# A change to a kernel

A Trainium2 kernel in raw Bass. Each change is traced through the code before it is run; then its result is given, and at the end why.

## The inputs

From the reference program:

~~~python
kernel_name = 'mk_macaron_d1_jaxref_r8_44e826'
~~~

The reference program's inputs, by name, type and shape:

~~~text
L0_attn_x: float32 [1, 2048, 128]
L0_attn_Wq: float32 [128, 128]
L0_attn_bq: float32 [128]
L0_attn_Wk: float32 [128, 128]
L0_attn_bk: float32 [128]
L0_attn_Wv: float32 [128, 128]
L0_attn_bv: float32 [128]
L0_attn_Wo: float32 [128, 128]
L0_attn_bo: float32 [128]
L0_ffn_ln1_w: float32 [128]
L0_ffn_ln2_w: float32 [128]
L0_ffn_wq: float32 [128, 128]
L0_ffn_wk: float32 [128, 64]
L0_ffn_wv: float32 [128, 64]
L0_ffn_wo: float32 [128, 128]
L0_ffn_router_w: float32 [128, 8]
L0_ffn_w_gate: float32 [8, 128, 448]
L0_ffn_w_up: float32 [8, 128, 448]
L0_ffn_w_down: float32 [8, 448, 128]
~~~

## The kernel

This version passes the check below. Parts that the changes do not touch are left out, as marked.

~~~python
import numpy as np
import concourse.bass as bass
from concourse import mybir
# ... lines 4 to 9 stand in the diff
T, D = 2048, 128
TT = T // 128
H, HD = 16, 8
HPG = 4
NG = H // HPG
CH = 512
NC = T // CH
TPC = CH // 128
KROWS = 96
GUARD = 9 * HD
E, M = 8, 448
MC, MR = 4, 112
NLAYER = 3
SCALE = float(1.0 / np.sqrt(np.float32(HD)))
MASKED = -1e30
ONES = float(np.array([0x3F803F80], np.uint32).view(np.float32)[0])
# ... lines 26 to 29 left out
TOPK = 2
NSLOT = (TOPK * T + E * 127) // 128
NK = TOPK * TT
# ... lines 33 to 37 left out
def core_schedule():
# ... lines 39 to 56 left out
    operands = [0.0, 0.0] + [float("inf")] * (NG - 2)
# ... lines 58 to 141 left out
def macaron_kernel(nc, x_in, w5, b4, vecs, wo_w, rope, router, w_gate, w_up, w_down, out):
    def sb(name, shape, dt=F32):
        return nc.alloc_sbuf_tensor(name, shape, dt)
    xs = sb("xs", [128, TT, D])
    x1 = sb("x1", [128, TT, D])
    hT = sb("hT", [128, T])
    qa = sb("qa", [128, 2, HPG, T], BF16)
    ka = sb("ka", [128, 2, HPG, T], BF16)
    vv = sb("vv", [128, TT, H, HD + 1])
    probs = sb("probs", [128, 2, HPG, CH])
    rtab = probs[:, :, :, :].rearrange("p a h t -> p a (h t)")
    onat = sb("onat", [128, TT, D])
    arena = sb("arena", [128, 11 * CH])
    hn = onat
    def tmp(n):
        return arena[:, n * CH:(n + 1) * CH]
    otf = sb("otf", [128, 2, CH])
    rec = sb("rec", [128, 2, CH])
    w5s = otf[:, :, :].rearrange("p a t -> p (a t)")[:, 0:5 * D].rearrange("p (w d) -> p w d", w=5)
    b4s = sb("b4s", [128, 7])
    vbc = sb("vbc", [128, 2, D])
    wos = sb("wos", [128, D + 1])
    rts = sb("rts", [128, E])
    wgs = sb("wgs", [128, E, M])
# ... lines 166 to 175 stand in the diff
    column = sb("column", [128, 128])
# ... lines 177 to 184 stand in the diff
    ones = sb("ones", [128, 128])
    kstep = sb("kstep", [128, TT])
    jstep = sb("jstep", [128, NSLOT])
    before = sb("before", [128, E, E])
    inti = sb("inti", [128, NSLOT + TT + NK + 128], I32)
    rw = sb("rw", [128, NSLOT * E])
    cnt = sb("cnt", [128, 4, E])
    posf = sb("posf", [128, TOPK, TT])
    posi = sb("posi", [128, TOPK, TT], I32)
# ... lines 194 to 198 left out
    revi = sb("revi", [128, E], mybir.dt.int32)
    rev = sb("rev", [128, E])
# ... lines 201 to 205 left out
    m3 = arena[0:16, CH:CH + MD * 3 * 64].bitcast(BF16).rearrange("p (j l t) -> p j l t", j=MD, l=3)
    mr = arena[0:16, 0:128]
    rden = sb("rden", [128, TPC, HPG, 1])
    gw = rec[:, :, :].rearrange("p a (b t e) -> p (a b) t e", t=TT, e=E)
    gs = sb("gs", [128, 6, TT])
    ps = nc.alloc_psum_tensor("ps", [128, 8, CH], F32)
    pflat = probs[:, :, :, :].rearrange("p a h t -> p (a h t)")
    sgb = [pflat[:, i * CH:i * CH + M] for i in (0, 1)]
    acb = [pflat[:, i * CH:i * CH + M] for i in (2, 3)]
    atb = [pflat[0:MR, i * CH:(i + 1) * CH].rearrange("p (c t) -> p c t", c=MC) for i in (4, 5)]
    qsplit = nc.dram_tensor("qsplit", [3, 128, T], BF16, kind="Internal").ap()
    ksplit = nc.dram_tensor("ksplit", [5, 128, T], BF16, kind="Internal").ap()
    guard = nc.dram_tensor("guard", [MD, 3, 16, 128], BF16, kind="Internal").ap()
    tokens = nc.dram_tensor("tokens", [T, D], F32, kind="Internal").ap()
    results = nc.dram_tensor("results", [TOPK * T, D], F32, kind="Internal").ap()
    weights_loaded = nc.alloc_semaphore("weights_loaded")
    sems = []
    def sem(name):
        s = nc.alloc_semaphore(name)
        sems.append(s)
        return s
# ... lines 227 to 229 left out
    pool_s = sem("pool_s")
# ... lines 231 to 265 left out
    output_normalised = sem("output_normalised")
    dve_core_s = sem("dve_core_s")
    dve_router_s = sem("dve_router_s")
    residual_added = sem("residual_added")
    squares_ready = sem("squares_ready")
    squares_done = sem("squares_done")
    root_ready = sem("root_ready")
    h2_ready = sem("h2_ready")
# ... lines 274 to 281 stand in the diff
    places_ready = sem("places_ready")
    slots_ready = sem("slots_ready")
    tokens_stored = sem("tokens_stored")
    tile_turned = sem("tile_turned")
    tile_copied = sem("tile_copied")
    gate_up_ready = sem("gate_up_ready")
    silu_ready = sem("silu_ready")
    act_ready = sem("act_ready")
    act_turned = sem("act_turned")
    act_copied = sem("act_copied")
    down_ready = sem("down_ready")
    out_copied = sem("out_copied")
    tile_loaded = [sem(f"tile_loaded{k}") for k in range(XR)]
    results_stored = [sem(f"results_stored{k}") for k in range(OR)]
# ... lines 296 to 301 stand in the diff
    all_sems = range(min(s.num for s in sems), max(s.num for s in sems) + 1)
    assert len(all_sems) == len(sems)
    chunks, events, _ = core_schedule()
    def group_end(g):
        return HPG * sum(TPC * (c + 1) for gg, c in chunks if gg <= g)
    pbuf = [arena[:, 8 * CH:11 * CH][:, k * 3 * CH // 2:(k + 1) * 3 * CH // 2] for k in (0, 1)]
    pbuf.append(rec[:, :, :].rearrange("p a t -> p (a t)")[:, 0:3 * CH // 2])
    spare = x1[:, :, :].rearrange("p t d -> p (t d)")
# ... lines 310 to 318 left out
    def load_operands(sp, g, cols, done):
        b, heads, rows = g % 2, slice(g * HPG, (g + 1) * HPG), 3 * HD
        for r in range(3):
            for src, at, dst in ((qsplit, 0, qa), (ksplit, r * HD, ka)):
                sp.dma_start(dst[r * rows:(r + 1) * rows, b, :, cols],
                             src.rearrange("l (i h) t -> (l i) h t", h=H)[at:at + rows, heads, cols]
# ... lines 325 to 329 left out
    with nc.Block() as block:
        @block.sync
        def _(sp):
            for c in range(NC):
                rows = slice(TPC * c, TPC * (c + 1))
                sp.dma_start(xs[:, rows, :], x_in[c * CH:(c + 1) * CH, :].rearrange("(t p) d -> p t d", p=128)
# ... lines 336 to 340 left out
        def _(pool):
            pool.memset(key_guard(1), ONES).then_inc(pool_s, 1)
            pool.wait_ge(pool_s, 1)
            n = 1
            for tile, value in ((identf, 0.0), (identb, 0.0), (mask_rows, 0.0)):
                pool.memset(tile[:, :], value).then_inc(pool_s, 1)
                n += 1
# ... lines 348 to 360 stand in the diff
            pool.affine_select(out=below[:, :], in_=below[:, :], compare_op=ALU.is_ge, fill=1.0,
                               base=0, pattern=[[-1, 128]], channel_multiplier=1).then_inc(const_ready, 1)
            pool.affine_select(out=before[:, :, :], in_=before[:, :, :], compare_op=ALU.is_ge, fill=1.0,
                               base=0, pattern=[[-1, E], [1, E]], channel_multiplier=0).then_inc(const_ready, 1)
            pool.tensor_copy(jstep[:, :], inti[:, 0:NSLOT]).then_inc(const_ready, 1)
            pool.tensor_copy(kstep[:, :], inti[:, NSLOT:NSLOT + TT]).then_inc(const_ready, 1)
            for tile in (identf, identb):
                pool.affine_select(out=tile[:, :], in_=tile[:, :], compare_op=ALU.not_equal, fill=1.0,
                                   base=0, pattern=[[-1, 128]], channel_multiplier=1).then_inc(const_ready, 1)
            pool.affine_select(out=mask_rows[:, :], in_=mask_rows[:, :], compare_op=ALU.is_ge, fill=MASKED,
                               base=0, pattern=[[-1, 128]], channel_multiplier=1).then_inc(const_ready, 1)
# ... lines 372 to 376 left out
        def _(dve):
            dve.memset(vv[:, :, :, :], 1.0).then_inc(dve_s, 1)
            dve.memset(key_guard(0), ONES).then_inc(dve_s, 1)
            for c in range(NC):
                dve.wait_ge(chunk_loaded[c], 16)
                for t in range(TPC * c, TPC * (c + 1)):
                    dve.bn_stats(stats[:, t, :], xs[:, t, :]).then_inc(stats_ready, 1)
# ... lines 384 to 388 left out
    with nc.Fori(0, NLAYER) as layer:
        with nc.Block() as block:
            @block.sync
            def _(sp):
                one = bass.ds(layer, 1)
                def load_table(c):
                    sp.dma_start(rtab[:, :, c * CH:(c + 1) * CH],
# ... lines 396 to 399 left out
                sp.dma_start(vbc[:, :, :].rearrange("p v d -> p (v d)"),
                             vecs[one].broadcast_to([128, 2 * D])).then_inc(vectors_loaded, 16)
# ... lines 402 to 419 left out
                bulk = [(rts[:, :], router), (wgs[:, :, :], w_gate.rearrange("e d m -> d e m")),
                        (wus[:, :, :], w_up.rearrange("e d m -> d e m")),
                        (wds[0:MR, :, :, :], w_down.rearrange("e (c p) d -> p e c d", p=MR))]
                for ev in events:
                    if ev[0] == "maxout":
# ... lines 425 to 435 left out
                        elif j == 1:
                            sp.wait_ge(guard_zeroed, 1)
                            load_operands(sp, 1, slice(0, T), group_loaded[1])
                        if BULK <= j < BULK + len(bulk):
                            dst, src = bulk[j - BULK]
                            with sp.If(layer == 0):
                                sp.dma_start(dst, src).then_inc(weights_loaded, 16)
                    elif ev[0] == "reload" and ev[1] + 2 < NG:
                        sp.wait_ge(guard_zeroed, ev[1] + 2)
                        load_operands(sp, ev[1] + 2, slice(0, T), group_loaded[ev[1] + 2])
# ... lines 446 to 450 left out
            def _(dve):
                n = [0]
                def link(ins):
                    n[0] += 1
                    ins.then_inc(dve_s, 1)
                    dve.wait_ge(dve_s, n[0])
                dve.tensor_scalar(rst[:, 0, :], mv[:, :, 1], LN_EPS, None, ALU.add)
                dve.tensor_scalar(rst[:, 1, :], mv[:, :, 1], b4s[:, C_MUL:C_MUL + 1], b4s[:, C_ADD:C_ADD + 1],
                                  ALU.mult, ALU.add).then_inc(variance_ready, 1)
                dve.wait_ge(roots_ready, 1)
                link(dve.reciprocal(rst[:, 0:2, :], rst[:, 2:4, :]))
                def norms(c):
                    for t in range(TPC * c, TPC * (c + 1)):
                        dve.tensor_scalar(hn[:, t, :], xs[:, t, :], mv[:, t, 0:1], rst[:, 1, t:t + 1],
                                          ALU.subtract, ALU.mult).then_inc(normed, 1)
                for c in range(NC):
                    norms(c)
                def remainder(i):
                    rotation, rest = terms(i)
                    dve.wait_ge(part0_ready, i + 1)
                    dve.tensor_tensor(rest, rotation, parts(i)[:, 0, :], ALU.subtract).then_inc(remainder_ready, 1)
                for i in range(2 * NC):
# ... lines 473 to 477 left out
                    for k in (0, 1):
                        dve.wait_ge(projected, 2 * i + k + 1)
                        dve.scalar_tensor_tensor(terms(i)[k], ps[:, 2 + 2 * which + k, :],
                                                 b4s[:, 2 * which + k:2 * which + k + 1], rtab[:, k, c * CH:(c + 1) * CH],
                                                 ALU.add, ALU.mult).then_inc(terms_ready, 1)
# ... lines 483 to 490 left out
                def link(ins):
                    n[0] += 1
                    ins.then_inc(dve_core_s, 1)
                    dve.wait_ge(dve_core_s, n[0])
                for ev in events:
# ... lines 496 to 500 left out
                    if kind == "rowmax":
# ... lines 502 to 504 left out
                        dve.tensor_reduce(mpart[:, j % MD, h0:h0 + some, qt, kc],
                                          ps[:, bank, 0:some * w].rearrange("p (h w) -> p h w", h=some),
                                          axis=AX.X, op=ALU.max).then_inc(filler_used, 1)
                        if final:
# ... lines 509 to 511 left out
                            dve.tensor_reduce(mx[:, j % MD, :], mpart[:, j % MD, :, :, 0:c + 1].rearrange("p h q c -> p (h q) c"), axis=AX.X,
                                              op=ALU.max, negate=True).then_inc(maxima_ready, 1)
                    elif kind == "maxout":
# ... lines 515 to 519 left out
                        dve.tensor_tensor(mr, src, m3[:, j % MD, 0, :], ALU.subtract).then_inc(filler_used, 1)
                        dve.wait_ge(filler_used, mi)
                        link(dve.tensor_copy(m3[:, j % MD, 1, :], mr))
                        dve.tensor_tensor(m3[:, j % MD, 2, :], mr, m3[:, j % MD, 1, :],
                                          ALU.subtract).then_inc(guard_split, 1)
                    elif kind == "normalise":
# ... lines 526 to 528 left out
                        link(dve.reciprocal(rden[:, :, :, :], turned[:, :, :, HD:HD + 1]))
                        dve.tensor_tensor(
                            onat[:, TPC * c:TPC * (c + 1), 32 * g:32 * g + 32].rearrange("p q (h i) -> p q h i", i=HD),
                            turned[:, :, :, 0:HD], rden[:, :, :, :].broadcast_to([128, TPC, HPG, HD]),
                            ALU.mult).then_inc(filler_used, 1)
                        dve.wait_ge(filler_used, mi)
                        dve.engine_nop().then_inc(output_normalised, 1)
                    elif kind == "turn":
                        c = ev[1]
                        dve.tensor_scalar(hT[:, c * CH:(c + 1) * CH], ps[:, bank, :], wos[:, D:D + 1], None,
                                          ALU.add).then_inc(filler_used, 1)
                    elif kind == "project":
                        c = ev[1]
                        rows = slice(TPC * c, TPC * (c + 1))
                        y = rec[:, 0, :].rearrange("p (t d) -> p t d", d=D)
                        dve.tensor_tensor(y, ps[:, bank, :].rearrange("p (t d) -> p t d", d=D),
                                          vbc[:, V_BO:V_BO + 1, :].broadcast_to([128, TPC, D]),
                                          ALU.add).then_inc(filler_used, 1)
# ... lines 547 to 549 left out
                        with dve.If(layer == 1):
                            dve.tensor_tensor(xs[:, rows, :], xs[:, rows, :], y, ALU.add).then_inc(residual_added, 1)
                            dve.wait_ge(residual_added, c + 1)
                            for t in range(TPC * c, TPC * (c + 1)):
                                dve.bn_stats(stats[:, t, :], xs[:, t, :]).then_inc(stats_ready, 1)
# ... lines 555 to 557 left out
                        with dve.If(layer != 1):
                            dve.tensor_tensor(x1[:, rows, :], x1[:, rows, :], y, ALU.add).then_inc(residual_added, 1)
                            dve.wait_ge(residual_added, c + 1)
                            for k in range(TPC):
                                t = TPC * c + k
                                dve.tensor_tensor_reduce(rec[:, 1, k * D:(k + 1) * D], x1[:, t, :], x1[:, t, :],
                                                         1.0, 0.0, ALU.mult, ALU.add, rst[:, 2, t:t + 1]
# ... lines 565 to 567 left out
            def _(pool):
                pool.memset(guard_rows(1), 0.0).then_inc(guard_zeroed, 1)
                pool.wait_ge(guard_zeroed, 1)
                def third(i):
                    pool.wait_ge(part1_ready, i + 1)
                    pool.tensor_tensor(parts(i)[:, 2, :], terms(i)[1], parts(i)[:, 1, :],
                                       ALU.subtract).then_inc(part2_ready, 1)
                for i in range(2 * NC):
                    rotation, other = terms(i)
                    pool.wait_ge(terms_ready, 2 * i + 2)
                    pool.tensor_tensor(rotation, rotation, other, ALU.add).then_inc(rotated, 1)
# ... lines 579 to 586 left out
                for t in range(TT):
                    pool.tensor_scalar(x1[:, t, :], xs[:, t, :], mv[:, t, 0:1], rst[:, 0, t:t + 1],
                                       ALU.subtract, ALU.mult).then_inc(x1_ready, 1)
                for ev in events:
                    if ev[0] == "scores":
                        _, s, j, kt, h = ev
                        if kt >= TPC * chunks[j][1] and h == HPG - 1:
                            pool.wait_ge(probs_ready, HPG * (s + 1))
                            own = probs[:, s % 2, :, 0:128]
                            pool.affine_select(out=own, in_=own, compare_op=ALU.is_ge, fill=0.0, base=0,
                                               pattern=[[0, HPG], [1, 128]], channel_multiplier=-1
# ... lines 598 to 604 left out
            def _(act):
                act.wait_ge(variance_ready, 1)
                act.activation(rst[:, 2:4, :], rst[:, 0:2, :], ACT.Sqrt).then_inc(roots_ready, 1)
                def second(i):
                    act.wait_ge(remainder_ready, i + 1)
                    act.activation(parts(i)[:, 1, :], terms(i)[1], ACT.Copy).then_inc(part1_ready, 1)
                def turned(c):
                    act.wait_ge(tokens_turned, c + 1)
                    act.activation(hT[:, c * CH:(c + 1) * CH], ps[:, c % 2, :], ACT.Copy,
                                   scale=b4s[:, C_LN1:C_LN1 + 1]).then_inc(tokens_copied, 1)
                turned(0)
                for c in range(NC):
                    if c + 1 < NC:
                        turned(c + 1)
                    for i in (2 * c, 2 * c + 1):
# ... lines 620 to 624 left out
                        act.activation(parts(i)[:, 0, :], terms(i)[0], ACT.Copy).then_inc(part0_ready, 1)
                    act.wait_ge(values_projected, c + 1)
                    act.activation(vv[:, TPC * c:TPC * (c + 1), :, 0:HD],
                                   ps[:, 6 + c % 2, :].rearrange("p (t h d) -> p t h d", t=TPC, h=H),
                                   ACT.Copy).then_inc(values_ready, 1)
                second(2 * NC - 2)
                second(2 * NC - 1)
                for ev in events:
                    if ev[0] == "scores":
# ... lines 634 to 640 left out
                        act.activation(probs[:, s % 2, h, 0:n], ps[:, u % SB, 0:n], ACT.Exp,
                                       scale=SCALE).then_inc(probs_ready, 1)
                    elif ev[0] == "evacuate":
# ... lines 644 to 647 left out
                        act.activation(otf[:, j % 2, :], ps[:, 6 + j % 2, :], ACT.Copy).then_inc(output_copied, 1)
            @block.tensor
            def _(pe):
                def turn_tokens(c):
                    for k in range(TPC):
# ... lines 653 to 656 left out
                        ins = pe.transpose(ps[:, c % 2, k * 128:(k + 1) * 128], hn[:, t, :], identf[:, :])
                    ins.then_inc(tokens_turned, 1)
                turn_tokens(0)
                for c in range(NC):
                    pe.wait_ge(tokens_copied, c + 1)
                    for w in range(4):
                        if c:
                            pe.wait_ge(terms_ready, 4 * (c - 1) + w + 1)
                        pe.matmul(ps[:, 2 + w, :], w5s[:, w, :], hT[:, c * CH:(c + 1) * CH],
# ... lines 666 to 670 left out
                    for k in range(TPC):
                        t = TPC * c + k
                        ins = pe.matmul(ps[:, 6 + c % 2, k * 128:(k + 1) * 128], hT[:, t * 128:(t + 1) * 128],
                                        w5s[:, W_V, :], start=True, stop=True)
                    ins.then_inc(values_projected, 1)
# ... lines 676 to 679 left out
                for ev in events:
# ... lines 681 to 686 left out
                    if kind == "rowmax":
# ... lines 688 to 695 left out
                        for k in range(some):
                            dst = ps[:, bank, k * n:(k + 1) * n]
                            ins = pe.matmul(dst, qa[0:KROWS, b, h0 + k, tile * 128:(tile + 1) * 128],
                                            ka[0:KROWS, b, h0 + k, kc * CH:kc * CH + n], start=True, stop=not diag)
                            if diag:
                                ins = pe.matmul(dst[:, n - 128:n], identb[:, :], mask_rows[:, :],
                                                start=False, stop=True)
                        ins.then_inc(filler_ready, 1)
# ... lines 704 to 707 left out
                    elif kind == "normalise":
                        j = ev[1]
                        pe.wait_ge(output_copied, j + 1)
                        for k in range(TPC):
                            ins = pe.transpose(ps[:, bank, k * 128:(k + 1) * 128],
                                               otf[:, j % 2, k * 128:(k + 1) * 128], identf[:, :])
                        ins.then_inc(filler_ready, 1)
                        written = mi
                    elif kind == "turn":
                        c = ev[1]
                        pe.wait_ge(filler_used, written)
                        for k in range(TPC):
                            ins = pe.transpose(ps[:, bank, k * 128:(k + 1) * 128], onat[:, TPC * c + k, :], identf[:, :])
                        ins.then_inc(filler_ready, 1)
                        written = mi
                    elif kind == "project":
                        c = ev[1]
                        pe.wait_ge(filler_used, written)
                        for k in range(TPC):
                            t = TPC * c + k
                            ins = pe.matmul(ps[:, bank, k * 128:(k + 1) * 128], hT[:, t * 128:(t + 1) * 128],
                                            wos[:, 0:D], start=True, stop=True)
                        ins.then_inc(filler_ready, 1)
# ... lines 731 to 745 left out
                    elif kind == "values":
# ... lines 747 to 752 left out
                        if kt == 0 and j >= 2:
                            pe.wait_ge(output_copied, j - 1)
                        for h in range(HPG):
                            ins = pe.matmul(ps[32 * h:32 * h + HD + 1, 6 + j % 2, q0:CH],
                                            vv[:, kt, g * HPG + h, :], probs[:, s % 2, h, 0:CH - q0],
                                            start=kt == 0, stop=kt == TPC * (c + 1) - 1)
                        ins.then_inc(values_weighted, 1)
        with nc.Block() as block:
# ... lines 761 to 766 stand in the diff
                        for k in range(TPC):
                            t = TPC * c + k
# ... lines 769 to 780 stand in the diff
                    pe.matmul(ps[:, 7, TT * E:2 * TT * E], ones[:, :], taken, start=True, stop=True).then_inc(ranks_ready, 1)
                    pe.wait_ge(moves_ready, 1)
# ... lines 783 to 790 stand in the diff
            def _(act):
                with act.If(layer != 1):
                    act.wait_ge(squares_ready, 1)
                    act.activation(rst[:, 2, :], rst[:, 2, :], ACT.Sqrt).then_inc(root_ready, 1)
# ... lines 795 to 802 stand in the diff
                    n = [0]
                    def link(ins):
                        n[0] += 1
                        ins.then_inc(dve_router_s, 1)
                        dve.wait_ge(dve_router_s, n[0])
                    dve.tensor_scalar(rst[:, 2, :], rst[:, 2, :], 1.0 / D, RMS_EPS, ALU.mult, ALU.add).then_inc(squares_ready, 1)
                    dve.wait_ge(root_ready, 1)
                    link(dve.reciprocal(rst[:, 3, :], rst[:, 2, :]))
# ... lines 811 to 842 stand in the diff
                    a, b = tot, 3
                    step = 1
                    while step < TT:
                        dst = gw[:, b, :, :]
                        dve.tensor_copy(dst[:, 0:step, :], a[:, 0:step, :])
                        link(dve.tensor_tensor(dst[:, step:TT, :], a[:, step:TT, :], a[:, 0:TT - step, :], ALU.add))
                        a, b = dst, 10 - b
                        step *= 2
                    total = a[:, TT - 1:TT, :]
                    link(dve.tensor_tensor(gw[:, 6, :, :], a, tot, ALU.subtract))
                    over = rw[:, 0:E * TT].rearrange("p (e k) -> p e k", e=E)
                    link(dve.tensor_tensor(over, total.rearrange("p o e -> p e o").broadcast_to([128, E, TT]),
                                           kstep[:, :].rearrange("p (o k) -> p o k", o=1).broadcast_to([128, E, TT]),
                                           ALU.is_gt))
                    link(dve.tensor_reduce(cnt[:, 0, :], over, axis=AX.X, op=ALU.add))
                    tri = rw[:, 0:E * E].rearrange("p (e f) -> p e f", e=E)
                    link(dve.tensor_tensor(tri, cnt[:, 0:1, :].broadcast_to([128, E, E]), before[:, :, :], ALU.mult))
                    link(dve.tensor_reduce(cnt[:, 1, :], tri, axis=AX.X, op=ALU.add))
                    link(dve.tensor_tensor(cnt[:, 2, :], cnt[:, 0, :], cnt[:, 1, :], ALU.add))
                    past = rw[:, 0:NSLOT * E].rearrange("p (j e) -> p j e", e=E)
                    link(dve.tensor_tensor(past, jstep[:, :].rearrange("p (j o) -> p j o", o=1).broadcast_to([128, NSLOT, E]),
                                           cnt[:, 2:3, :].broadcast_to([128, NSLOT, E]), ALU.is_ge))
                    link(dve.tensor_reduce(etf[:, :], past, axis=AX.X, op=ALU.add))
                    dve.tensor_scalar(eti[:, :], etf[:, :], float(E - 1), None, ALU.min)
                    link(dve.tensor_scalar(cnt[:, 3, :], cnt[:, 1, :], 128.0, None, ALU.mult))
                    link(dve.tensor_tensor(gw[:, 6, :, :], gw[:, 6, :, :], cnt[:, 3:4, :].broadcast_to([128, TT, E]), ALU.add))
                    link(dve.tensor_tensor(gw[:, 6, :, :], gw[:, 6, :, :],
                                           ps[:, 7, 0:TT * E].rearrange("p (t e) -> p t e", e=E), ALU.add))
                    link(dve.tensor_tensor(gw[:, 3, :, :], gw[:, 6, :, :], gw[:, 2, :, :], ALU.mult))
                    link(dve.tensor_tensor(gw[:, 7, :, :], gw[:, 6, :, :], gw[:, 4, :, :], ALU.mult))
                    dve.tensor_reduce(posf[:, 0, :], gw[:, 3, :, :], axis=AX.X, op=ALU.add)
                    link(dve.tensor_reduce(posf[:, 1, :], gw[:, 7, :, :], axis=AX.X, op=ALU.add))
# ... lines 875 to 877 left out
                    link(dve.tensor_scalar(posb[:, 1, :], at, 127, None, ALU.bitwise_and))
                    link(dve.tensor_copy(posr[:, :, :], posb[:, :, :]))
                    def each(a, n):
                        return a.rearrange("p (k o) -> p k o", o=1).broadcast_to([128, NK, n])
                    def place(q):
                        ks = slice(8 * q, 8 * q + 8)
                        dve.tensor_tensor(places[:, ks, :],
                                          posr[:, 1, ks].rearrange("p (k o) -> p k o", o=1).broadcast_to([128, 8, 128]),
                                          column[:, :].rearrange("p (o c) -> p o c", o=1).broadcast_to([128, 8, 128]),
                                          ALU.is_equal).then_inc(places_ready, 1)
                    hit = onat[:, :, :].rearrange("p t d -> p (t d)")[:, 0:NK * NSLOT].rearrange("p (k u) -> p k u", k=NK)
                    link(dve.tensor_tensor(hit, each(posr[:, 0, :], NSLOT),
# ... lines 890 to 905 stand in the diff
                    sp.wait_ge(h2_ready, TT)
                    sp.dma_start(tokens.rearrange("(t p) d -> p t d", p=128), h2).then_inc(tokens_stored, 16)
                    sp.wait_ge(tokens_stored, 16)
        with nc.Block() as block:
            @block.gpsimd
            def _(pool):
                with pool.If(layer != 1):
                    def gather(u):
                        if u >= XR:
                            pool.wait_ge(tile_turned, u - XR + 1)
                        pool.indirect_dma_start(xring[:, u % XR, :], None, tokens,
                                                bass.IndirectOffsetOnAxis(ap=from_row[:, u:u + 1], axis=0)
# ... lines 918 to 920 left out
                    for u in range(NSLOT):
# ... lines 922 to 924 left out
                        pool.indirect_dma_start(results, bass.IndirectOffsetOnAxis(ap=to_row[:, u:u + 1], axis=0),
                                                obuf[:, u % OR, :], None, bounds_check=TOPK * T - 1,
                                                oob_is_err=False).then_inc(results_stored[u % OR], 16)
                    for k in range(XR):
                        pool.wait_ge(tile_loaded[k], 16 * len(range(k, NSLOT, XR)))
                    for k in range(OR):
                        pool.wait_ge(results_stored[k], 16 * len(range(k, NSLOT, OR)))
# ... lines 932 to 938 stand in the diff
                    pool.dma_reset(swdge_sems)
            @block.sync
            def _(sp):
                with sp.If(layer != 1):
                    for k in range(OR):
                        sp.wait_ge(results_stored[k], 16 * len(range(k, NSLOT, OR)))
                    for c in range(NC):
                        rows = slice(c * CH, (c + 1) * CH)
                        sp.dma_start(arena[:, rows].rearrange("p (t d) -> p t d", d=D),
                                     results[rows, :].rearrange("(t p) d -> p t d", p=128)
# ... lines 949 to 955 stand in the diff
            @block.tensor
            def _(pe):
                def turn(u):
                    pe.wait_ge(tile_loaded[u % XR], 16 * (u // XR + 1))
                    if u:
                        pe.wait_ge(tile_copied, u)
                    pe.transpose(ps[:, 7, 0:128], xring[:, u % XR, :], identf[:, :]).then_inc(tile_turned, 1)
                with pe.If(layer != 1):
                    turn(0)
                    experts = []
                    for i in range(NSLOT + 2):
                        if i + 1 < NSLOT:
                            turn(i + 1)
                        if i < NSLOT:
                            expert = pe.value_load(eti[0:1, i:i + 1], min_val=0, max_val=E - 1)
                            experts.append(expert)
                            pe.wait_ge(tile_copied, i + 1)
                            if i >= 2:
                                pe.wait_ge(act_ready, i - 1)
                            for k, w in ((0, wgs), (1, wus)):
                                pe.matmul(ps[:, 2 * (i % 2) + k, 0:M], xt[:, i % 2, :],
                                          w[:, bass.ds(expert, 1), :].rearrange("p o m -> p (o m)"),
                                          start=True, stop=True).then_inc(gate_up_ready, 1)
                        if 1 <= i <= NSLOT:
                            u = i - 1
                            pe.wait_ge(act_ready, u + 1)
                            if u >= 2:
                                pe.wait_ge(act_copied, u - 1)
                            for k in range(MC):
                                ins = pe.transpose(ps[0:MR, 4 + u % 2, k * 128:(k + 1) * 128],
                                                   acb[u % 2][:, k * MR:(k + 1) * MR], identf[:, :])
                            ins.then_inc(act_turned, 1)
                        if i >= 2:
# ... lines 989 to 992 left out
                            for k in range(MC):
                                ins = pe.matmul(ps[:, 6, 0:D], atb[u % 2][:, k, :],
                                                wds[0:MR, bass.ds(experts[u], 1), k, :].rearrange("p o d -> p (o d)"),
                                                start=k == 0, stop=k == MC - 1)
                            ins.then_inc(down_ready, 1)
            @block.scalar
            def _(act):
                def copy_turned(u):
# ... lines 1001 to 1003 left out
                    act.activation(xt[:, u % 2, :], ps[:, 7, 0:128], ACT.Copy).then_inc(tile_copied, 1)
                with act.If(layer != 1):
                    copy_turned(0)
                    for i in range(NSLOT + 1):
                        if i + 1 < NSLOT:
                            copy_turned(i + 1)
                        if i < NSLOT:
                            act.wait_ge(gate_up_ready, 2 * i + 1)
                            if i >= 2:
                                act.wait_ge(act_ready, i - 1)
                            act.activation(sgb[i % 2], ps[:, 2 * (i % 2), 0:M], ACT.Silu).then_inc(silu_ready, 1)
                        if i:
                            u = i - 1
                            act.wait_ge(act_turned, u + 1)
                            if u >= 2:
                                act.wait_ge(down_ready, u - 1)
                            act.activation(atb[u % 2], ps[0:MR, 4 + u % 2, :].rearrange("p (c t) -> p c t", c=MC),
                                           ACT.Copy).then_inc(act_copied, 1)
                    for k in range(OR):
                        act.wait_ge(results_stored[k], 16 * len(range(k, NSLOT, OR)))
                    for c in range(NC):
                        rows = slice(T + c * CH, T + (c + 1) * CH)
# ... lines 1026 to 1031 stand in the diff
                    for c in range(NC):
                        rows = slice(TPC * c, TPC * (c + 1))
                        dve.scalar_tensor_tensor(x1[:, rows, :], x1[:, rows, :], 0.5, xs[:, rows, :],
                                                 ALU.mult, ALU.add).then_inc(halved, 1)
                    for i in range(NSLOT + 2):
                        if i < NSLOT:
                            dve.wait_ge(silu_ready, i + 1)
# ... lines 1039 to 1046 stand in the diff
                            if u >= OR:
                                dve.wait_ge(results_stored[u % OR], 16 * (u // OR))
                            dve.tensor_copy(obuf[:, u % OR, :], ps[:, 6, 0:D]).then_inc(out_copied, 1)
# ... lines 1050 to 1060 stand in the diff
                        for t in range(TPC * c, TPC * (c + 1)):
                            dve.bn_aggr(mv[:, t, :], stats[:, t, :]).then_inc(squares_done, 1)
                    dve.wait_ge(squares_done, 2 * TT)
        nc.all_engine_barrier(sems_to_clear=all_sems)
def rotary_tables():
    i = np.arange(HD // 2, dtype=np.float32)
    pos = np.arange(T, dtype=np.float32)
    ffn = pos[:, None] * (np.float32(1.0) / np.float32(10000.0) ** (2 * i / np.float32(HD)))[None, :]
    att = pos[:, None] * (np.float32(10000.0) ** (np.float32(-2.0) * i / np.float32(HD)))[None, :]
    tabs = []
    for angle, sign in ((ffn, -1.0), (att, 1.0), (ffn, -1.0)):
        angle = angle.astype(np.float32)
        cos, sin = np.cos(angle), np.sin(angle)
        c8 = np.concatenate([cos, cos], 1).T
        s8 = np.concatenate([np.float32(sign) * sin, sin], 1).T
        tabs.append(np.stack([np.repeat(c8, H, 0), np.repeat(s8, H, 0)], 1))
    return np.ascontiguousarray(np.stack(tabs).astype(np.float32))
def kernel(**inputs):
# ... lines 1079 to 1085 left out
    def heads(w):
        return np.repeat(w.reshape(D, -1, HD), rep, axis=1).reshape(D, H * HD)
    fq, fk, fv = v[f + "wq"], heads(v[f + "wk"]), heads(v[f + "wv"])
    ffn5 = np.stack([fq, fq[:, other_half], fk, fk[:, other_half], fv], 1)
    aq, ak, av = v[a + "Wq"].T, v[a + "Wk"].T, v[a + "Wv"].T
    att5 = np.stack([aq, aq, ak, ak, av], 1)
    zero, one = np.zeros(D, np.float32), np.ones(D, np.float32)
# ... lines 1093 to 1098 left out
    wo_f, wo_a = v[f + "wo"], v[a + "Wo"].T
    by_dim = np.arange(H * HD).reshape(H, HD).T.reshape(-1)
# ... lines 1101 to 1103 left out
    arrays = {
        "x_in": v[a + "x"].reshape(T, D),
# ... lines 1106 to 1108 left out
        "wo_w": np.stack([np.concatenate([w, b.reshape(D, 1)], 1)
# ... lines 1110 to 1119 left out
    out = nc.dram_tensor("out", (T, D), F32, kind="ExternalOutput").ap()
    macaron_kernel(nc, *args, out)
    r = run(nc, [arrays], core_ids=[0])
    return r.results[0]["out"].reshape(1, T, D)
~~~

## The check

Each version is built for the chip and then run in the instruction-level simulator with its race detector on. The run must end, and the outputs must be finite and agree with the reference within bounds. A version can fail by a data race, a semaphore race, a deadlock, NaN or inf, wrong values, a read of memory that it has not written, or a refusal by the build. The simulator fills memory that was never written with NaN and refuses most reads of bytes that still belong to an earlier tile. The race detector takes semaphore waits and drains, with what follows from them, as order. Queue order serves between TensorE's matmuls and transposes, except in the row-tile case below; on another engine it does not order a compute instruction's write after an earlier compute instruction's read, whatever the distance. It also counts as data races, when nothing orders them, two engines on one PSUM bank and 32-partition quadrant, reads included; two matmuls from different row tiles of one tiling mode into one bank and quadrant; and two Pool instructions in which different Q7 cores both read or both write the same 16 partitions, the cores being counted from each operand's start partition. A wait on an engine's compute instruction covers its earlier compute instructions. Most reads of SBUF or PSUM bytes last written under another tensor's name are refused, padding included.

## Change 1, to the kernel above

~~~diff
--- before.py
+++ after.py
@@ -4,6 +4,7 @@
 F32 = mybir.dt.float32
 BF16 = mybir.dt.bfloat16
 I32 = mybir.dt.int32
+F16 = mybir.dt.float16
 ALU = mybir.AluOpType
 ACT = mybir.ActivationFunctionType
 AX = mybir.AxisListType
@@ -166,10 +167,10 @@
     wus = sb("wus", [128, E, M])
     wds = sb("wds", [128, E, MC, D])
     h2 = arena[:, 0:T].rearrange("p (t d) -> p t d", d=D)
-    moves = arena[:, T:T + NK * 2 * NSLOT].rearrange("p (k s u) -> p k s u", k=NK, s=2)
-    xr0 = T + NK * 2 * NSLOT
+    moves = arena[:, T:T + NK * NSLOT // 2].bitcast(F16).rearrange("p (k u) -> p k u", k=NK)
+    xr0 = T + NK * NSLOT // 2
     xring = arena[:, xr0:xr0 + XR * D].rearrange("p (b c) -> p b c", b=XR)
-    places = probs[:, :, :, :].rearrange("p a h t -> p (a h t)").rearrange("p (k c) -> p k c", k=NK)
+    places = rtab[:, 0, :].bitcast(F16).rearrange("p (k c) -> p k c", k=NK)
     xt = hT[:, 0:2 * 128].rearrange("p (b t) -> p b t", b=2)
     obuf = hT[:, 256:256 + OR * D].rearrange("p (b d) -> p b d", b=OR)
     number = sb("number", [128, TOPK, TT])
@@ -177,8 +178,7 @@
     top_w = sb("top_w", [128, TOPK, TT])
     posr = sb("posr", [128, 2, NK])
     posb = sb("posb", [128, 2, NK], I32)
-    slot_w = sb("slot_w", [128, NSLOT])
-    slot_f = sb("slot_f", [128, NSLOT])
+    slot_f = sb("slot_f", [128, 4, NSLOT])
     to_row = sb("to_row", [128, NSLOT], I32)
     from_row = sb("from_row", [128, NSLOT], I32)
     below = sb("below", [128, 128])
@@ -274,8 +274,8 @@
     h2_turned = sem("h2_turned")
     h2_copied = sem("h2_copied")
     logits_ready = sem("logits_ready")
-    logits_shifted = sem("logits_shifted")
-    logits_exp = sem("logits_exp")
+    gap_ready = sem("gap_ready")
+    gap_exp = sem("gap_exp")
     taken_ready = sem("taken_ready")
     ranks_ready = sem("ranks_ready")
     moves_ready = sem("moves_ready")
@@ -296,6 +296,7 @@
     results_loaded = [sem(f"results_loaded{c}") for c in range(NC)]
     seconds_loaded = [sem(f"seconds_loaded{c}") for c in range(NC)]
     halved = sem("halved")
+    firsts_weighted = sem("firsts_weighted")
     output_stored = sem("output_stored")
     sum_ready = sem("sum_ready")
     swdge_sems = range(tile_loaded[0].num, results_stored[-1].num + 1)
@@ -348,13 +349,14 @@
             pool.iota(revi[:, :], pattern=[[-1, E]], base=E, channel_multiplier=0).then_inc(pool_s, 1)
             pool.iota(inti[:, 0:NSLOT], pattern=[[1, NSLOT]], base=0, channel_multiplier=0).then_inc(pool_s, 1)
             pool.iota(inti[:, NSLOT:NSLOT + TT], pattern=[[128, TT]], base=0, channel_multiplier=0).then_inc(pool_s, 1)
-            pool.iota(inti[:, NSLOT + TT:NSLOT + TT + NK], pattern=[[T, TOPK], [128, TT]], base=-TOPK * T,
-                      channel_multiplier=1).then_inc(pool_s, 1)
+            pool.iota(inti[:, NSLOT + TT:NSLOT + 2 * TT], pattern=[[128, TT]], base=1, channel_multiplier=1).then_inc(pool_s, 1)
+            pool.iota(inti[:, NSLOT + 2 * TT:NSLOT + 3 * TT], pattern=[[-128, TT]], base=-1,
+                      channel_multiplier=-1).then_inc(pool_s, 1)
             pool.iota(inti[:, NSLOT + TT + NK:], pattern=[[1, 128]], base=0, channel_multiplier=0).then_inc(pool_s, 1)
             pool.memset(below[:, :], 0.0).then_inc(pool_s, 1)
             pool.memset(ones[:, :], 1.0).then_inc(pool_s, 1)
             pool.memset(before[:, :, :], 0.0).then_inc(pool_s, 1)
-            pool.wait_ge(pool_s, n + 8)
+            pool.wait_ge(pool_s, n + 9)
             pool.tensor_copy(number[:, :, :].rearrange("p k t -> p (k t)"),
                              inti[:, NSLOT + TT:NSLOT + TT + NK]).then_inc(const_ready, 1)
             pool.tensor_copy(column[:, :], inti[:, NSLOT + TT + NK:]).then_inc(const_ready, 1)
@@ -761,6 +763,13 @@
             @block.tensor
             def _(pe):
                 with pe.If(layer != 1):
+                    def logits(c):
+                        pe.wait_ge(h2_copied, c + 1)
+                        for t in range(TPC * c, TPC * (c + 1)):
+                            ins = pe.matmul(ps[:, 6, t * E:(t + 1) * E], hT[:, t * 128:(t + 1) * 128], rts[:, :],
+                                            start=True, stop=True)
+                        ins.then_inc(logits_ready, 1)
+                    pe.wait_ge(weights_loaded, 64)
                     for c in range(NC):
                         if c >= 2:
                             pe.wait_ge(h2_copied, c - 1)
@@ -769,12 +778,9 @@
                             pe.wait_ge(h2_ready, t + 1)
                             ins = pe.transpose(ps[:, 4 + c % 2, k * 128:(k + 1) * 128], h2[:, t, :], identf[:, :])
                         ins.then_inc(h2_turned, 1)
-                    pe.wait_ge(weights_loaded, 64)
-                    for t in range(TT):
-                        pe.wait_ge(h2_copied, t // TPC + 1)
-                        ins = pe.matmul(ps[:, 6, t * E:(t + 1) * E], hT[:, t * 128:(t + 1) * 128], rts[:, :],
-                                        start=True, stop=True)
-                    ins.then_inc(logits_ready, 1)
+                        if c:
+                            logits(c - 1)
+                    logits(NC - 1)
                     pe.wait_ge(taken_ready, 1)
                     taken = gw[:, 5, :, :].rearrange("p t e -> p (t e)")
                     pe.matmul(ps[:, 7, 0:TT * E], below[:, :], taken, start=True, stop=True)
@@ -783,8 +789,7 @@
                     for q in range(NK // 8):
                         pe.wait_ge(places_ready, q + 1)
                         for k in range(8 * q, 8 * q + 8):
-                            ins = pe.matmul(ps[:, 4, 0:2 * NSLOT], places[:, k, :],
-                                            moves[:, k, :, :].rearrange("p s u -> p (s u)"),
+                            ins = pe.matmul(ps[:, 4, 0:NSLOT], places[:, k, :], moves[:, k, :],
                                             start=k == 0, stop=k == NK - 1)
                     ins.then_inc(slots_ready, 1)
             @block.scalar
@@ -795,8 +800,8 @@
                     for c in range(NC):
                         act.wait_ge(h2_turned, c + 1)
                         act.activation(hT[:, c * CH:(c + 1) * CH], ps[:, 4 + c % 2, :], ACT.Copy).then_inc(h2_copied, 1)
-                    act.wait_ge(logits_shifted, 1)
-                    act.activation(gw[:, 0, :, :], gw[:, 0, :, :], ACT.Exp).then_inc(logits_exp, 1)
+                    act.wait_ge(gap_ready, 1)
+                    act.activation(gs[:, 0, :], gs[:, 5, :], ACT.Exp).then_inc(gap_exp, 1)
             @block.vector
             def _(dve):
                 with dve.If(layer != 1):
@@ -811,32 +816,23 @@
                     for t in range(TT):
                         dve.scalar_tensor_tensor(h2[:, t, :], x1[:, t, :], rst[:, 3, t:t + 1], vbc[:, V_LN2, :],
                                                  ALU.mult, ALU.mult).then_inc(h2_ready, 1)
-                    dve.wait_ge(logits_ready, 1)
+                    dve.wait_ge(logits_ready, NC)
                     lg = ps[:, 6, 0:TT * E].rearrange("p (t e) -> p t e", e=E)
                     shape = [128, TT, E]
                     def wide(k):
                         return gs[:, k, :].rearrange("p (t o) -> p t o", o=1).broadcast_to(shape)
                     revb = rev[:, :].rearrange("p (o e) -> p o e", o=1).broadcast_to(shape)
-                    link(dve.tensor_reduce(gs[:, 0, :], lg, axis=AX.X, op=ALU.max))
-                    dve.tensor_tensor(gw[:, 0, :, :], lg, wide(0), ALU.subtract).then_inc(logits_shifted, 1)
-                    dve.wait_ge(logits_exp, 1)
-                    link(dve.tensor_reduce(gs[:, 1, :], gw[:, 0, :, :], axis=AX.X, op=ALU.add))
-                    link(dve.reciprocal(gs[:, 0, :], gs[:, 1, :]))
-                    link(dve.tensor_tensor(gw[:, 1, :, :], gw[:, 0, :, :], wide(0), ALU.mult))
                     def pick(src, dst, peak, at):
                         link(dve.tensor_reduce(gs[:, peak, :], src, axis=AX.X, op=ALU.max))
                         link(dve.tensor_tensor(gw[:, 7, :, :], src, wide(peak), ALU.is_equal))
                         link(dve.tensor_tensor(gw[:, 7, :, :], gw[:, 7, :, :], revb, ALU.mult))
                         link(dve.tensor_reduce(gs[:, at, :], gw[:, 7, :, :], axis=AX.X, op=ALU.max))
                         link(dve.tensor_tensor(dst, revb, wide(at), ALU.is_equal))
-                    pick(gw[:, 1, :, :], gw[:, 2, :, :], 2, 3)
-                    link(dve.scalar_tensor_tensor(gw[:, 3, :, :], gw[:, 2, :, :], -2.0, gw[:, 1, :, :], ALU.mult, ALU.add))
+                    pick(lg, gw[:, 2, :, :], 2, 3)
+                    link(dve.scalar_tensor_tensor(gw[:, 3, :, :], gw[:, 2, :, :], MASKED, lg, ALU.mult, ALU.add))
                     pick(gw[:, 3, :, :], gw[:, 4, :, :], 4, 3)
                     dve.tensor_tensor(gw[:, 5, :, :], gw[:, 2, :, :], gw[:, 4, :, :], ALU.add).then_inc(taken_ready, 1)
-                    link(dve.tensor_tensor(gs[:, 5, :], gs[:, 2, :], gs[:, 4, :], ALU.add))
-                    link(dve.reciprocal(gs[:, 0, :], gs[:, 5, :]))
-                    for k in range(TOPK):
-                        dve.scalar_tensor_tensor(top_w[:, k, :], gs[:, 2 + 2 * k, :], 0.5, gs[:, 0, :], ALU.mult, ALU.mult)
+                    dve.tensor_tensor(gs[:, 5, :], gs[:, 4, :], gs[:, 2, :], ALU.subtract).then_inc(gap_ready, 1)
                     dve.wait_ge(ranks_ready, 1)
                     tot = gw[:, 0, :, :]
                     link(dve.tensor_copy(tot, ps[:, 7, TT * E:2 * TT * E].rearrange("p (t e) -> p t e", e=E)))
@@ -890,16 +886,23 @@
                                            jstep[:, :].rearrange("p (o u) -> p o u", o=1).broadcast_to([128, NK, NSLOT]),
                                            ALU.is_equal))
                     place(0)
-                    dve.tensor_tensor(moves[:, :, 0, :], hit, each(number[:, :, :].rearrange("p k t -> p (k t)"), NSLOT), ALU.mult)
-                    dve.tensor_tensor(moves[:, :, 1, :], hit, each(top_w[:, :, :].rearrange("p k t -> p (k t)"), NSLOT),
+                    dve.tensor_tensor(moves, hit, each(number[:, :, :].rearrange("p k t -> p (k t)"), NSLOT),
                                       ALU.mult).then_inc(moves_ready, 1)
                     for q in range(1, NK // 8):
                         place(q)
+                    dve.wait_ge(gap_exp, 1)
+                    link(dve.tensor_scalar(gs[:, 1, :], gs[:, 0, :], 1.0, None, ALU.add))
+                    link(dve.reciprocal(gs[:, 2, :], gs[:, 1, :]))
+                    dve.tensor_scalar(top_w[:, 0, :], gs[:, 2, :], 0.5, None, ALU.mult)
+                    dve.scalar_tensor_tensor(top_w[:, 1, :], gs[:, 2, :], 0.5, gs[:, 0, :], ALU.mult, ALU.mult)
                     dve.wait_ge(slots_ready, 1)
-                    dve.tensor_copy(slot_w[:, :], ps[:, 4, NSLOT:2 * NSLOT])
-                    link(dve.tensor_scalar(slot_f[:, :], ps[:, 4, 0:NSLOT], float(TOPK * T), None, ALU.add))
-                    link(dve.tensor_copy(to_row[:, :], slot_f[:, :]))
-                    link(dve.tensor_scalar(from_row[:, :], to_row[:, :], T - 1, None, ALU.bitwise_and))
+                    found = ps[:, 4, 0:NSLOT]
+                    dve.tensor_scalar(slot_f[:, 1, :], found, 0.0, float(T), ALU.is_lt, ALU.mult)
+                    link(dve.tensor_scalar(slot_f[:, 0, :], found, 0.0, -1.0, ALU.max, ALU.add))
+                    dve.tensor_scalar(from_row[:, :], slot_f[:, 0, :], 0.0, None, ALU.max)
+                    link(dve.tensor_scalar(slot_f[:, 2, :], found, 0.0, float(TOPK * T + 1), ALU.is_equal, ALU.mult))
+                    link(dve.tensor_tensor(slot_f[:, 3, :], slot_f[:, 1, :], slot_f[:, 2, :], ALU.add))
+                    link(dve.tensor_tensor(to_row[:, :], slot_f[:, 3, :], slot_f[:, 0, :], ALU.add))
             @block.sync
             def _(sp):
                 with sp.If(layer != 1):
@@ -932,7 +935,7 @@
                     pool.wait_ge(halved, NC)
                     for c in range(NC):
                         rows = slice(TPC * c, TPC * (c + 1))
-                        pool.wait_ge(results_loaded[c], 16)
+                        pool.wait_ge(firsts_weighted, TPC * (c + 1))
                         pool.tensor_tensor(x1[:, rows, :], x1[:, rows, :],
                                            arena[:, c * CH:(c + 1) * CH].rearrange("p (t d) -> p t d", d=D),
                                            ALU.add).then_inc(sum_ready, 1)
@@ -949,7 +952,7 @@
                                      ).then_inc(results_loaded[c], 16)
                 with sp.If(layer == NLAYER - 1):
                     for c in range(NC):
-                        sp.wait_ge(residual_added, NC + c + 1)
+                        sp.wait_ge(residual_added, NC + TPC * (c + 1))
                         sp.dma_start(out[c * CH:(c + 1) * CH, :].rearrange("(t p) d -> p t d", p=128),
                                      xs[:, TPC * c:TPC * (c + 1), :]).then_inc(output_stored, 16)
                     sp.wait_ge(output_stored, 16 * NC)
@@ -1026,6 +1029,10 @@
                         act.dma_start(arena[:, rows].rearrange("p (t d) -> p t d", d=D),
                                       results[rows, :].rearrange("(t p) d -> p t d", p=128)
                                       ).then_inc(seconds_loaded[c], 16)
+                    for t in range(TT):
+                        act.wait_ge(results_loaded[t // TPC], 16)
+                        act.activation(arena[:, t * D:(t + 1) * D], arena[:, t * D:(t + 1) * D], ACT.Copy,
+                                       scale=top_w[:, 0, t:t + 1]).then_inc(firsts_weighted, 1)
             @block.vector
             def _(dve):
                 with dve.If(layer != 1):
@@ -1039,8 +1046,8 @@
                             dve.wait_ge(gate_up_ready, 2 * i + 2)
                             if i >= 2:
                                 dve.wait_ge(act_turned, i - 1)
-                            dve.scalar_tensor_tensor(acb[i % 2], sgb[i % 2], slot_w[:, i:i + 1],
-                                                     ps[:, 2 * (i % 2) + 1, 0:M], ALU.mult, ALU.mult).then_inc(act_ready, 1)
+                            dve.tensor_tensor(acb[i % 2], sgb[i % 2], ps[:, 2 * (i % 2) + 1, 0:M],
+                                              ALU.mult).then_inc(act_ready, 1)
                         if i >= 2:
                             u = i - 2
                             dve.wait_ge(down_ready, u + 1)
@@ -1050,11 +1057,11 @@
                     for c in range(NC):
                         rows = slice(TPC * c, TPC * (c + 1))
                         dve.wait_ge(seconds_loaded[c], 16)
-                        dve.wait_ge(sum_ready, c + 1)
-                        dve.tensor_tensor(xs[:, rows, :], x1[:, rows, :],
-                                          arena[:, T + c * CH:T + (c + 1) * CH].rearrange("p (t d) -> p t d", d=D),
-                                          ALU.add).then_inc(residual_added, 1)
-                        dve.wait_ge(residual_added, NC + c + 1)
+                        for t in range(TPC * c, TPC * (c + 1)):
+                            dve.wait_ge(sum_ready, c + 1)
+                            dve.scalar_tensor_tensor(xs[:, t, :], arena[:, T + t * D:T + (t + 1) * D], top_w[:, 1, t:t + 1],
+                                                     x1[:, t, :], ALU.mult, ALU.add).then_inc(residual_added, 1)
+                        dve.wait_ge(residual_added, NC + TPC * (c + 1))
                         for t in range(TPC * c, TPC * (c + 1)):
                             dve.bn_stats(stats[:, t, :], xs[:, t, :]).then_inc(stats_ready, 1)
                         dve.wait_ge(stats_ready, TPC * (c + 1))
~~~

### Trace

1. The hunks, in diff order.
- `F16` alias.
- `moves` becomes fp16 at arena word T, `xr0` drops, and `places` becomes fp16 in `rtab[:, 0, :]`.
- `slot_w` goes and `slot_f` becomes [128, 4, NSLOT].
- Semaphores `logits_shifted`/`logits_exp` become `gap_ready`/`gap_exp`, and `firsts_weighted` is new.
- Two iotas replace one, and the wait becomes `n + 9`.
- PE logits go per chunk into bank 6; the slots matmul into bank 4 has 39 columns.
- ACT exponentiates the gap in `gs`.
- DVE picks straight from PSUM logits.
- DVE has one `moves` product, then late weights and new slot decoding.
- Pool waits on `firsts_weighted`; the SP output wait becomes `NC + TPC*(c+1)`.
- ACT weights the firsts; the DVE activation drops the slot weight; DVE adds the seconds per token tile.

2. Sizes. NSLOT = 5112 // 128 = 39 and NK = 32. `moves` takes 32*39/2 = 624 words, or 1248 fp16 elements, at 2048..2671. `places` takes 2048 words, or 4096 fp16 elements = 32*128. `xring` starts at 2672 instead of 4544, so its end moves down too. Does the ring now collide with the seconds, loaded at words 2048..4095? ACT loads them only after `act.wait_ge(results_stored[k], ...)` for every k. Store u comes after the down matmul, which depends on transpose u of the ring. All ring reads are therefore finished, which closes it.

3. Iotas. First choices get 1 + 128t + p, from 1 to 2048. Second choices get -1 - 128t - p, from -1 down to -2048. Integers to magnitude 2048 are exact in fp16. The ranges 39+16..39+32 and 39+32..39+48 fill exactly the NK columns that `number` copies. The `pool_s` additions printed after `n` number nine: revi, five iotas into `inti` (slots, kstep, two numbers, column), and three memsets. That matches `n + 9`.

4. PE logits. For c = 0 and 1 the transposes fill banks 4 and 5; c = 2 waits for `h2_copied` 1 and c = 3 for 2. `logits(c)` waits for c + 1. Four increments meet `dve.wait_ge(logits_ready, NC)`. Could DVE read bank 6 while PE writes it? The fourth increment sits on the last logits matmul, and later PE writes use banks 7 and 4. Bank 4 was last read by the ACT copy of c = 2, covered when `logits(3)` waited for 4. Both are ordered.

5. Selection. `pick(lg, ...)` uses one PSUM tensor and one SBUF operand each time, which is legal for VectorE. `MASKED` times a one-hot plus logits suppresses the winner. ACT reads `gs[5]` after `gap_ready` and writes `gs[0]`, whose next reader follows `gap_exp`. Weights are 0.5/(1+e) and 0.5e/(1+e), the renormalised pair. Overwriting `gs[2]` follows many linked waits that cover the subtraction. This part is sound.

6. Slot matrix. For each occupied slot one (choice, token) pair contributes, so `found` is token+1 for a first choice, -(token+1) for a second, and 0 for an empty slot. Both operands are fp16 and the output is fp32 in PSUM.

7. Decoding. The lines are `slot_f[:, 1, :], found, 0.0, float(T), ALU.is_lt, ALU.mult` and `slot_f[:, 0, :], found, 0.0, -1.0, ALU.max, ALU.add`. Does the second recover the token for both signs?
- First choice, token 5: found = 6, max gives 6, minus 1 gives 5. `from_row` = 5 and `to_row` = 0 + 0 + 5 = 5. Right.
- Empty: found = 0, giving -1. `from_row` = 0 and `to_row` = 4097 - 1 = 4096, above the bound 4095, so it is skipped. Right.
- Second choice, token 5: found = -6, max(-6, 0) = 0, minus 1 gives -1. `from_row` = max(-1, 0) = 0 and `to_row` = 2048 + 0 - 1 = 2047. The right pair would be 5 and 2053.
- Second choice, token 2047: found = -2048 gives the same 0 and 2047.
The magnitude is lost: `ALU.max` with zero discards it, and no later line takes it from `found`. Every second choice gathers token 0 and scatters to row 2047.

8. Consequence in `results`. Only rows 0..2047 are ever scattered to. Rows 2048..4095 of this Internal DRAM tensor have no other printed writer. In layer 0, ACT loads `slice(T + c * CH, T + (c + 1) * CH)` of `results` into arena words 2048..4095. Those rows were never written, so they hold the simulator's NaN. That these rows are never written is certain on every schedule.

9. Repeated row 2047. Second choices number 2048 over 39 slots, so rows repeat both inside a scatter and across scatters. The Trainium skill's DMA page says repeated destination indices keep one writer's data. Neighbouring stores use different `results_stored` semaphores and nothing orders u against u + 1. Whether the detector resolves indirect rows to addresses is not shown, so a race report is possible but not settled. Row 2047 would otherwise be wrong.

10. Remaining places. ACT scales each first tile after `results_loaded[t // 4]`; Pool's wait of 4(c+1) covers the chunk. DVE raises `residual_added` to 4 + 4(c+1), 20 at the last chunk, matching SP's wait. Without `slot_w`, the activation product has one PSUM operand. `top_w` is written in the router block and read in the next one. Nothing else fails here.

11. Weighing. The certain fault is the sign decoding: half the results rows are never written yet are read and summed. The first symptom should be NaN in the seconds. An uninitialised-read report is its near twin, and a race on row 2047 is a less certain earlier stop. The forecast is failure by NaN.

Verdict before the run: it produces NaN or inf (chance of passing: 3 in 100).

### Result

The version failed with a data race.

~~~text
RaceCondition: Single-core race (core 0)
WRITE(results) without proper synchronization with prior op WRITE(results) that updates results_stored0 to 16, but this WRITE only waited on results_stored0 >= 0. Both are SDMA packets (numbered per (queue, engine) ring, over the whole run, in the order their producers registered them): prior is packets on SWDGE queue 0 (qPoolDynamic) engines 0,1,2,3,4,5,6,7,8,9,10,11,12,13,14,15 (#7 on engine 0); current is packets on SWDGE queue 0 (qPoolDynamic) engines 0,1,2,3,4,5,6,7,8,9,10,11,12,13,14,15 (#9 on engine 0): the two DMAs spray these bytes over their engines differently (or the simulator does [cut]
Prior Instruction I-7986 :  PL DMACopy out=[dt.float32@results_set:[[128, 4096], [1, 128]]] in=[dt.float32@hT_set+256:[[2048, 128], [1, 128]], dt.int32@to_row_set:[[39, 128], [1, 1]], R[Pool_val_4095_7984]] queue=qPoolDynamic mode=Copy oob_is_err=False cce_op=AluOpType.bypass single_packet=False ant_dge_precooked=False  update:S[results_stored0]+=16
Current Instruction I-7993 :  PL DMACopy out=[dt.float32@results_set:[[128, 4096], [1, 128]]] in=[dt.float32@hT_set+384:[[2048, 128], [1, 128]], dt.int32@to_row_set+1:[[39, 128], [1, 1]], R[Pool_val_4095_7991]] queue=qPoolDynamic mode=Copy oob_is_err=False cce_op=AluOpType.bypass single_packet=False ant_dge_precooked=False  update:S[results_stored1]+=16
~~~

## Trying a fix

Steps 7 and 9 found this fault. The message's two Pool scatters, I-7986 through `to_row_set` and I-7993 through `to_row_set+1`, collide in `results`; they signal `results_stored0` and `results_stored1`. A repair must supply the magnitude of `found`, which makes occupied rows distinct.

~~~diff
--- before.py
+++ after.py
@@ -899,5 +899,6 @@
                     found = ps[:, 4, 0:NSLOT]
                     dve.tensor_scalar(slot_f[:, 1, :], found, 0.0, float(T), ALU.is_lt, ALU.mult)
-                    link(dve.tensor_scalar(slot_f[:, 0, :], found, 0.0, -1.0, ALU.max, ALU.add))
+                    link(dve.tensor_scalar(slot_f[:, 2, :], found, -1.0, -1.0, ALU.mult, ALU.add))
+                    link(dve.scalar_tensor_tensor(slot_f[:, 0, :], found, -1.0, slot_f[:, 2, :], ALU.add, ALU.max))
                     dve.tensor_scalar(from_row[:, :], slot_f[:, 0, :], 0.0, None, ALU.max)
                     link(dve.tensor_scalar(slot_f[:, 2, :], found, 0.0, float(TOPK * T + 1), ALU.is_equal, ALU.mult))
~~~

The maximum of `found - 1` and `-found - 1` is the token for either sign and -1 for an empty slot, so rows become distinct and both halves of `results` are filled. Each instruction reads one PSUM tensor, and `link` orders the reuse of `slot_f[:, 2, :]`. The new risk is one more count on `dve_router_s`, harmless unless a left-out wait uses it. A second fault behind the race could still appear, but the printed waits appear sound. Chance of passing: 90 in 100.

The patched version passed the check.

The pass confirms that taking both signs' magnitude ends the race and that nothing hidden behind it fails the check; the patched version was not run on a chip. The patch cures the fault: each occupied slot again gets its own row. The fp16 `moves`, the signed numbers and the late weights stay. The cost is one more Vector instruction and one more `link` wait, which the dependence on `slot_f[:, 2, :]` needs.

## Why change 1 failed

The deciding rule is on the Trainium skill's DMA page: nothing orders DMAs across the 16 engines, and a completion wait is what orders a later one. Before the change the scatters were just as unordered. What protected them was that occupied slots had distinct destination rows and that empty slots went past `bounds_check=TOPK * T - 1`. A chip would be harmed too: second choices gather token 0, and rows 2048 to 4095 are never scattered to.

The trace in hindsight. Step 7 holds on a recount. Step 9 saw the repeated row across scatters but set it aside: "Whether the detector resolves indirect rows to addresses is not shown". The passing kernel answers that. It issues its scatters into `results` under different `results_stored` semaphores, with nothing to order u against u + 1, and it passes. The detector must therefore separate rows, and equal rows then conflict.

Step 11 also ranked by certainty without the order of events. ACT loads the upper half of `results` only after `act.wait_ge(results_stored[k], 16 * len(range(k, NSLOT, OR)))` for every k, so all scatters come before any unwritten row can be read. Its forecast of NaN as the first symptom was therefore false. The unwritten rows of step 8 were a later fault of the failing version that no run reached. The patched version does not have it, since its second choices reach rows 2048 to 4095. The nine Pool increments of step 3 and the 20 for `residual_added` in step 10 stand on a recount.

To carry over. When a change recomputes the destination rows of scatters that no semaphore orders, work one value of each sign and the empty case through to the row, and check that rows stay distinct across scatters. A row that two unordered scatters both write is a race, whatever reads it later.
